# A change to a kernel

A Trainium2 kernel in raw Bass. Each change is traced through the code before it is run; then its result is given, and at the end why.

## The inputs

The reference program's inputs, by name, type and shape:

~~~text
x: float32 [6250, 128]
src: int32 [200000]
dst: int32 [200000]
edge_attr_128: float32 [200000, 128]
L0_gnn_W: float32 [128, 128]
L0_gnn_att_src: float32 [4, 32]
L0_gnn_att_dst: float32 [4, 32]
L0_gnn_bias: float32 [128]
L1_gnn_We: float32 [128, 128]
L1_gnn_be: float32 [128]
L1_gnn_W1: float32 [256, 128]
L1_gnn_b1: float32 [128]
L1_gnn_W2: float32 [128, 128]
L1_gnn_b2: float32 [128]
~~~

## The kernel

This version passes the check below. Parts that the changes do not touch are left out, as marked.

~~~python
import concourse.bass as bass
from concourse import mybir
from contextlib import ExitStack
FP32 = mybir.dt.float32
INT32 = mybir.dt.int32
BF16 = mybir.dt.bfloat16
ALU = mybir.AluOpType
ACT = mybir.ActivationFunctionType
AX = mybir.AxisListType
N = 6250
E = 200000
C = 128
# ... lines 13 to 16 left out
NP = 125
NT = N // NP
SPLIT = 112
J = 16
GE = 128 * J
NG = -(-E // GE)
# ... lines 23 to 28 stand in the diff
BIG = 1e30
FAR = 1e6
NX = 48
assert NX >= N // WIN and NX % 2 == 0
DUMMY = N
TAB = C + H + 1
TW = TAB + H
# ... lines 36 to 40 left out
ST = TAB + C
def gnn_kernel(nc, x, src, dst, attr, W, att_src, att_dst, bias0, We, be, W1, b1, W2, b2, out):
    ctx = ExitStack()
    with ctx:
        def sb(name, shape, dt=FP32):
            return ctx.enter_context(nc.sbuf_tensor(name, shape, dt))
# ... lines 47 to 50 left out
        table0 = dram("table0", [N, TAB])
        table1 = dram("table1", [N, C])
        dlogit = dram("dlogit", [NPAD, DL])
        peak = dram("peak", [NPAD, H])
        sums0 = dram("sums0", [NPAD, ST])
# ... lines 56 to 61 stand in the diff
        o = 2 * J * TAB
        AT = [big[:, o + b * J * C:o + (b + 1) * J * C].rearrange("p (j c) -> p j c", c=C) for b in range(2)]
        o += 2 * J * C
        SEL = [big[:, o + b * J * WIN:o + (b + 1) * J * WIN].rearrange("p (j w) -> p j w", w=WIN)
               for b in range(2)]
        assert o + 2 * J * WIN <= NT * ST
# ... lines 68 to 74 left out
        dsti = sb("dsti", [128, NG, J], INT32)
        dd = sb("dd", [128, NG, J])
        drel = sb("drel", [128, NG, J])
        cont = sb("cont", [128, NG, J])
        isl = sb("isl", [128, NG, J])
        cin = sb("cin", [128, NG])
        thru = sb("thru", [128, NG])
# ... lines 82 to 88 left out
        before = sb("before", [128, NG])
# ... lines 90 to 100 left out
        ident = sb("ident", [128, 128])
# ... lines 102 to 105 left out
        wcat = sb("wcat", [128, TW])
# ... lines 107 to 114 left out
        bes = sb("bes", [128, 1])
        beb = sb("beb", [128, 128])
# ... lines 117 to 121 left out
        stat = sb("stat", [128, NT, 6])
        lnw = sb("lnw", [128, 4, NT])
        rstd = sb("rstd", [128, NT])
        nmr = sb("nmr", [128, NT])
        epsc = sb("epsc", [128, 1])
        rden = sb("rden", [128, NT, H])
        hb = [sb(f"hb{b}", [128, 2, 128]) for b in range(2)]
        hT = [sb(f"hT{b}", [128, 2, 128]) for b in range(2)]
# ... lines 130 to 171 left out
        pv = [bank(f"pv{b}") for b in range(2)]
        pa = [bank(f"pa{b}") for b in range(2)]
        pt = [bank(f"pt{b}") for b in range(2)]
# ... lines 175 to 182 left out
        sumV = [pv[b][:, 0:TAB] for b in range(2)]
        sumA = [pv[b][:, TAB:ST] for b in range(2)]
        sums = [pv[b][:, 0:ST] for b in range(2)]
        finT = pa[1][:, 0:2 * C]
        finY = pa[1][:, 256:256 + C]
        ptH = [pt[b][:, :].bitcast(BF16) for b in range(2)]
        wps = pm[:, 400:400 + H * J].rearrange("p (j c) -> p j c", c=H)
        S = {}
        def s(name):
# ... lines 192 to 200 stand in the diff
            mnew_b nu_b node_b fd_b fold_b sttr stcp look lin_b lre_b zs_b zm_b w_b wp_b vw_b am_b vm_b
            ms_b mt_b merged
            sum_in den_r o_n o_b o_r x1_done ln2 y_ready tab1_done tab1_out zpad
            ext ext_cols ext_mm ext_done drx_b drx2_b rank_b sp_turn tab0_out dl_done sum1_out newton fin x1_f xw_load nmr_f h_f ftr_f ht_f ym_f y_f xb_f xb_out y_out gaps fin_turn zt_f zu_f zy_f zo_f xr_load z_out thru_c selh_b pkf_b pr_b pk1_b pk2_b mgs_b sh0_b sr_b sh1_b sh2_b lks_b dl thru4_b chain beb_done i20 i21 g20 g21 sel2 vm2 z_load z_add z_store g2_started
# ... lines 205 to 208 left out
        def nodes(ap, width_from, width_to):
            return ap[0:N, width_from:width_to].rearrange("(p t) c -> p t c", t=NT)
        def after(eng, sm, n, lag=0):
            if isinstance(n, int) and n - lag < 0:
                return
            eng.wait_ge(sm, n + (1 - lag))
        def after_dma(eng, sm, count):
            if isinstance(count, int) and count <= 0:
                return
            eng.wait_ge(sm, count * 16)
        def pairs(eng, body, first, count, peel_last=False):
            lo = first
            if first == 0:
                for b in range(2):
                    body(b, b, 0)
                lo = 1
            hi = first + count - (1 if peel_last else 0)
            with eng.Fori(lo, hi) as it:
                for b in range(2):
                    body(it * 2 + b, b, it)
            if peel_last:
                for b in range(2):
                    body(2 * hi + b, b, hi)
# ... lines 232 to 235 left out
            with eng.Fori(NG // 2, NG // 2 + NX // 2) as it:
                for b in range(2):
                    body(it * 2 + b, b, it)
        def extra(eng, what, n, most):
# ... lines 240 to 247 stand in the diff
                sp.dma_start(attm[h * F:(h + 1) * F, h:h + 1],
                             att_src[h, :].rearrange("(f a) -> f a", a=1)).then_inc(s("consts_in"), 16)
                sp.dma_start(attm[h * F:(h + 1) * F, H + 1 + h:H + 2 + h],
                             att_dst[h, :].rearrange("(f a) -> f a", a=1)).then_inc(s("consts_in"), 16)
            sp.dma_start(wes[:, :], We).then_inc(s("consts_in"), 16)
            sp.dma_start(w1a[:, :], W1[0:C, :]).then_inc(s("consts_in"), 16)
            sp.dma_start(w1b[:, :], W1[C:2 * C, :]).then_inc(s("consts_in"), 16)
            sp.dma_start(w2s[:, :], W2).then_inc(s("consts_in"), 16)
            sp.dma_start(bes[:, :], be.rearrange("(p a) -> p a", a=1)).then_inc(s("consts_in"), 16)
            sp.dma_start(b1s[:, :], b1.rearrange("(p a) -> p a", a=1)).then_inc(s("consts_in"), 16)
            sp.dma_start(b0s[:, :], bias0.rearrange("(a n) -> a n", a=1).to_broadcast([128, C]))\
                .then_inc(s("consts_in"), 16)
            sp.dma_start(b2s[:, :], b2.rearrange("(a n) -> a n", a=1).to_broadcast([128, C]))\
                .then_inc(s("consts_in"), 16)
            sp.dma_start(dsti[:, 0:NG - 1, :],
                         dst[0:(NG - 1) * GE].rearrange("(g p j) -> p g j", p=128, j=J))\
                .then_inc(s("idx_dst"), 16)
            sp.dma_start(dsti[:, NG - 1, :], dst[LAST:E].rearrange("(p j) -> p j", j=J))\
                .then_inc(s("idx_dst"), 16)
            sp.wait_ge(s("pad_z"), 1)
            pads = NPAD - N
            zero = init[:, H:H + 1]
            for ap, wd in ((dlogit, DL), (peak, H), (sums0, ST), (sums1, C)):
                rows = ap[N:NPAD, :].rearrange("(p q) c -> p (q c)", p=75)
                n_el = pads // 75 * wd
                done = 0
                while done < n_el:
# ... lines 275 to 284 stand in the diff
                    sp.dma_start(nodes(ap, to, to + wd)[lo:hi], tab[lo:hi, :, frm:frm + wd])\
                        .then_inc(s("tab_out"), 16)
                sp.dma_start(nodes(sums0, C, ST)[lo:hi],
                             init[lo:hi, :].rearrange("p (a c) -> p a c", a=1).to_broadcast([hi - lo, NT, ST - C]))\
                    .then_inc(s("tab_out"), 16)
            def load_edges(n, b, it, start):
                after_dma(sp, s(f"gat{b}"), it * J)
                sp.sem_inc(s("sp_turn"), 1)
                sp.dma_start(idx[b][:, :], src[bass.DynSlice(start, GE)].rearrange("(p j) -> p j", j=J))\
                    .then_inc(s(f"idx{b}"), 16)
                after(sp, s("am_b"), n, 2)
                sp.dma_start(AT[b], attr[bass.DynSlice(start, GE), :].rearrange("(p j) c -> p j c", j=J))\
                    .then_inc(s(f"attr{b}"), 16)
            def load_peak(n, b, base):
                after_dma(sp, s("m_store"), n)
                sp.dma_start(newold[b][:, 1, :], peak[bass.DynSlice(base, WIN), :]).then_inc(s("st_load"), 16)
                sp.dma_start(node[b][:, 0:DL], dlogit[bass.DynSlice(base, WIN), :]).then_inc(s("st_load"), 16)
            def store_peak(n, b, base):
                after(sp, s("mnew_b"), n)
                sp.dma_start(peak[bass.DynSlice(base, WIN), :], newold[b][:, 0, :]).then_inc(s("m_store"), 16)
            def load_sums(n, base, is_extra=False):
# ... lines 306 to 308 left out
                sp.dma_start(state[:, :], sums0[bass.DynSlice(base, WIN), :]).then_inc(s("s_load"), 16)
                if not is_extra:
                    after(sp, s("x1_f"), n, 1)
                    sp.dma_start(fxw[:, :], x[bass.DynSlice(base, WIN), :]).then_inc(s("xw_load"), 16)
            def store_sums(n, base):
                after(sp, s("merged"), n)
                sp.dma_start(sums0[bass.DynSlice(base, WIN), :], state[:, :]).then_inc(s("s_store"), 16)
            def store_residual(n, base):
                after_dma(sp, s("xb_out"), n)
                after(sp, s("xb_f"), n)
                sp.dma_start(resid[bass.DynSlice(base, WIN), :], fxb[:, :]).then_inc(s("xb_out"), 16)
            def store_projected(n, base):
                sp.wait_ge(s("y_out"), n * 32 + 16)
                after(sp, s("y_f"), n)
                sp.dma_start(table1[bass.DynSlice(base, WIN), :], fy[:, :]).then_inc(s("y_out"), 16)
                sp.dma_start(sums1[bass.DynSlice(base, WIN), :], fy[:, :]).then_inc(s("y_out"), 16)
# ... lines 325 to 328 left out
            sp.wait_ge(s("pad_out"), 16 * PADS)
            sp.wait_ge(s("tab_out"), 16 * 8)
            def base_of(g):
                return sp.value_load(basei[0:1, bass.DynSlice(g, 1)], min_val=0, max_val=TOP)
            def item(n, b, it):
                base = base_of(n)
                load_peak(n, b, base)
                before_first = isinstance(n, int) and n == 0
# ... lines 337 to 340 left out
                if not isinstance(n, int) or n + 2 < NG - 1:
# ... lines 342 to 347 left out
                if not (isinstance(n, int) and n < 2):
# ... lines 349 to 373 left out
            with sp.If(uncovered(sp) > 0):
                extra_pairs(sp, extra_item)
                for lo, hi in ((0, SPLIT), (SPLIT, NP)):
                    sp.dma_start(allsum[lo:hi], nodes(sums0, 0, ST)[lo:hi]).then_inc(s("sum_in"), 16)
                sp.wait_ge(s("tab1_done"), 1)
                for ap, written in ((table1, "tab1_out"), (sums1, "sum1_out")):
                    for lo, hi in ((0, SPLIT), (SPLIT, NP)):
                        sp.dma_start(nodes(ap, 0, C)[lo:hi], tab[lo:hi, :, 0:C]).then_inc(s(written), 16)
# ... lines 382 to 384 left out
            def load_idx(n, b, it, start):
                after_dma(sp, s(f"g2{b}"), it * J)
                sp.sem_inc(s("sp_turn"), 1)
                sp.dma_start(idx[b][:, :], src[bass.DynSlice(start, GE)].rearrange("(p j) -> p j", j=J))\
                    .then_inc(s(f"i2{b}"), 16)
            def load_z(n, base, is_extra=False):
# ... lines 391 to 393 left out
                sp.dma_start(state[:, 0:C], sums1[bass.DynSlice(base, WIN), :]).then_inc(s("z_load"), 16)
                if not is_extra:
                    after(sp, s("zo_f"), n, 1)
                    sp.dma_start(fxw[:, :], resid[bass.DynSlice(base, WIN), :]).then_inc(s("xr_load"), 16)
            def store_z(n, base):
                after(sp, s("z_add"), n)
                sp.dma_start(sums1[bass.DynSlice(base, WIN), :], state[:, 0:C]).then_inc(s("z_store"), 16)
            for b in range(2):
                load_idx(b, b, 0, b * GE)
            def item2(n, b, it):
                if not isinstance(n, int) or n + 2 < NG - 1:
# ... lines 405 to 412 left out
                sp.dma_start(out[bass.DynSlice(base, WIN), :], fy[:, :]).then_inc(s("z_out"), 16)
# ... lines 414 to 429 left out
            with sp.If(uncovered(sp) > 0):
                extra_pairs(sp, extra_item2)
                for lo, hi in ((0, SPLIT), (SPLIT, NP)):
                    sp.dma_start(zin[lo:hi], nodes(sums1, 0, C)[lo:hi]).then_inc(s("z_in"), 16)
                sp.wait_ge(s("zc_o"), NT)
                for lo, hi in ((0, SPLIT), (SPLIT, NP)):
                    sp.dma_start(nodes(out, 0, C)[lo:hi], tab[lo:hi, :, 0:C]).then_inc(s("out_w"), 16)
                sp.wait_ge(s("out_w"), 32)
                sp.sem_inc(s("sp_turn"), 1)
# ... lines 439 to 444 stand in the diff
            pool.wait_ge(s("pool_c"), 3)
            pool.iota(iotaf[:, :], [[1, 128]], base=0, channel_multiplier=0,
                      allow_small_or_imprecise_dtypes=True).then_inc(s("pad_z"), 1)
# ... lines 448 to 451 left out
            tiles = [(ident, 0, 1, [[-1, 128]]), (shp, 1, 1, [[-1, 128]]), (shn, -1, 1, [[-1, 128]]),
                     (pick[0], 0, 1, [[0, 128]]), (pick[1], -127, 1, [[0, 128]]), (pick[2], -DUP, 1, [[0, 128]])]
# ... lines 454 to 457 left out
            pool.memset(tails[:, :], -BIG).then_inc(s("pool_c"), 1)
            pool.wait_ge(s("pool_c"), 12)
            for tl, base, cm, pat in tiles:
                pool.affine_select(out=tl[:, :], in_=tl[:, :], compare_op=ALU.not_equal, fill=1.0,
                                   base=base, pattern=pat, channel_multiplier=cm).then_inc(s("pool_c"), 1)
            for c, base in ((0, 0), (1, -127)):
# ... lines 464 to 469 stand in the diff
                for j in range(J):
                    if n is not None and j % QUART == 0 and not (isinstance(n, int) and n < 2):
                        pool.wait_ge(s("vm_b"), n * 4 + (j // QUART - 7))
                        pool.sem_inc(s(started), 1)
                    pool.indirect_dma_start(
# ... lines 475 to 481 stand in the diff
            with pool.If(uncovered(pool) > 0):
                extra_pairs(pool, item)
                pool.wait_ge(s("tab1_out"), 32)
# ... lines 485 to 489 left out
            pairs(pool, item2, 0, NG // 2)
# ... lines 491 to 494 left out
        def _(act):
            def a(out_, in_, func, name, **kw):
                return nc.scalar.activation(out_, in_, func, **kw).then_inc(s(name), 1)
            act.wait_ge(s("pad_z"), 1)
            a(iotap, iotaf[:, :], ACT.Copy, "iota_p")
            act.wait_ge(s("pool_c"), 20)
            a(identH[:, :], ident[:, :], ACT.Copy, "iota_p")
            act.wait_ge(s("w_t"), 2)
            a(wT[:, :], pt[0][:, 0:128], ACT.Copy, "w_tc")
            a(weT[:, :], pt[0][:, 128:256], ACT.Copy, "w_tc")
            act.wait_ge(s("w_aux"), 3)
            a(wcat[:, C:TW], pt[1][:, 0:2 * H + 1], ACT.Copy, "w_auxc")
            a(wew[:, :], pt[1][:, 128:256], ACT.Copy, "w_auxc")
            a(bew[:, :], pt[1][:, 256:384], ACT.Copy, "w_auxc")
            def standard_deviation(k):
                act.wait_ge(s("ln_a"), k)
                a(lnw[0:NP, 1, :], lnw[0:NP, 0, :], ACT.Sqrt, "ln_sq", bias=epsc[0:NP, 0:1])
            def normalised(t, b, k, lag_name):
                a(hb[b][0:NP, 0, :], xs[0:NP, bass.DynSlice(t, 1), :].rearrange("p a c -> p (a c)"),
                  ACT.Relu, "h_ready", scale=rstd[0:NP, bass.DynSlice(t, 1)],
# ... lines 515 to 524 stand in the diff
            def evacuate_window(m):
                after(act, s("ftr_f"), m)
                a(fhT[:, :], finT, ACT.Copy, "ht_f")
            def item(n, b, it, is_extra=False):
                finish_before = not is_extra and not (isinstance(n, int) and n == 0)
# ... lines 530 to 533 left out
                if not (isinstance(n, int) and n == 0):
# ... lines 535 to 546 left out
                a(V[b][:, :, C:C + H], lre[:, :, :], ACT.Exp, "w_b")
                if finish_before:
                    evacuate_window(n - 1)
            pairs(act, item, 0, NG // 2)
# ... lines 551 to 557 stand in the diff
                  ACT.Copy, "y_ready")
            with act.If(uncovered(act) > 0):
                extra_pairs(act, lambda n, b, it: item(n, b, it, True))
                standard_deviation(2)
                act.wait_ge(s("ln_b"), 2)
                pairs(act, node1, 0, NT // 2)
            def item2(n, b, it):
                after(act, s("zt_f"), n)
                a(fhT[:, 0:C], pt[0][:, 0:WIN], ACT.Relu, "zu_f", bias=b1s[:, 0:1])
            pairs(act, item2, 0, NG // 2)
            def node2(t, b, it):
                after(act, s("zc_t"), t, 2)
                a(hb[b][0:NP, 0, :], zin[0:NP, bass.DynSlice(t, 1), :].rearrange("p a c -> p (a c)"),
                  ACT.Copy, "zc_r")
                after(act, s("zc_t"), t)
                a(hT[b][:, 0, 0:NP], pt[b][:, 0:NP], ACT.Relu, "zc_u", bias=b1s[:, 0:1])
            with act.If(uncovered(act) > 0):
                act.wait_ge(s("z_in"), 32)
                pairs(act, node2, 0, NT // 2)
        @block.tensor
        def _(pe):
            pe.wait_ge(s("pool_c"), 20)
            pe.wait_ge(s("consts_in"), 16 * CONSTS)
            nc.tensor.transpose(pt[0][:, 0:128], wcat[:, 0:C], ident[:, :]).then_inc(s("w_t"), 1)
            nc.tensor.transpose(pt[0][:, 128:256], wes[:, :], ident[:, :]).then_inc(s("w_t"), 1)
            pe.wait_ge(s("w_tc"), 2)
            nc.tensor.matmul(pt[1][:, 0:2 * H + 1], wT[:, :], attm[:, :], start=True, stop=True)\
                .then_inc(s("w_aux"), 1)
            nc.tensor.matmul(pt[1][:, 128:256], weT[:, :], w1b[:, :], start=True, stop=True)\
                .then_inc(s("w_aux"), 1)
            pe.wait_ge(s("beb_done"), 1)
# ... lines 589 to 606 stand in the diff
            nc.tensor.matmul(pa[0][:, 128:128 + NG], shn[:, :], dd[:, :, 0], start=True, stop=True)\
                .then_inc(s("shifted"), 1)
            nc.tensor.matmul(pa[0][:, 256:256 + NG - 1], pick[0][:, :], dd[:, 0:NG - 1, 0], start=True, stop=True)\
                .then_inc(s("shifted"), 1)
            nc.tensor.matmul(pa[0][:, 256 + NG - 1:256 + NG], pick[2][:, :], dd[:, NG - 1, 0:1],
                             start=True, stop=True).then_inc(s("shifted"), 1)
            nc.tensor.matmul(pa[0][:, 384:384 + NG], pick[1][:, :], dd[:, :, J - 1], start=True, stop=True)\
                .then_inc(s("shifted"), 1)
            pe.wait_ge(s("ext_cols"), 1)
            for i in range(3):
                nc.tensor.matmul(pa[1][0:1, i * 128:(i + 1) * 128], extc[:, i:i + 1], ident[:, :],
# ... lines 618 to 620 left out
            def transpose_window(m):
# ... lines 622 to 624 left out
                nc.tensor.transpose(finT[:, 0:C], fh[:, :], ident[:, :])
                nc.tensor.transpose(finT[:, C:2 * C], state[:, TAB:ST], ident[:, :]).then_inc(s("ftr_f"), 1)
# ... lines 627 to 630 left out
            def item(n, b, it, is_extra=False):
                finish_before = not is_extra and not (isinstance(n, int) and n == 0)
                def attribute_sums(lo, hi):
                    for j in range(lo, hi):
                        ins = nc.tensor.matmul(sumA[b], SEL[b][:, j, :], AT[b][:, j, :],
                                               start=(j == 0), stop=(j == J - 1))
                    return ins
                after(pe, s("thru4_b"), n)
                nc.tensor.transpose(thruP, thru4[b][:, :], ident[:, :]).then_inc(s("thruT_b"), 1)
                after(pe, s("selh_b"), n)
                for r in range(2):
                    if not (isinstance(n, int) and n == 0):
                        pe.wait_ge(s("stcp"), n * 2 + (r - 1))
                    for q in range(8):
                        ins = nc.tensor.transpose(ptH[r][:, q * 128:(q + 1) * 128],
                                                  selH[:, 8 * r + q, :], identH[:, :])
                    ins.then_inc(s("sttr"), 1)
                after(pe, s("pre1_b"), n)
                after(pe, s("thru_c"), n)
                nc.tensor.transpose(tailT, pre1[:, :, J - 1], ident[:, :]).then_inc(s("tailT_b"), 1)
                after(pe, s("tails_b"), n)
                nc.tensor.matmul(cback, tails[:, 0:128], ident[0:H, 0:H], start=True, stop=True)\
# ... lines 653 to 658 left out
                for j in range(J):
                    ins = nc.tensor.matmul(mg, selH[:, j, :], peaks[:, j, :], start=(j == 0), stop=(j == J - 1))
                ins.then_inc(s("mg_b"), 1)
# ... lines 662 to 664 left out
                for j in range(J):
                    ins = nc.tensor.matmul(lk[:, j, :], selT[:, j * 128:(j + 1) * 128], parts[b],
                                           start=True, stop=True)
                ins.then_inc(s("look"), 1)
# ... lines 669 to 671 left out
                for q in range(4):
# ... lines 673 to 675 left out
                    for j in range(q * QUART, (q + 1) * QUART):
                        ins = nc.tensor.matmul(sumV[b], SEL[b][:, j, :], V[b][:, j, :],
                                               start=(j == 0), stop=(j == J - 1))
                    ins.then_inc(s("vm_b"), 1)
            pairs(pe, item, 0, NG // 2)
# ... lines 681 to 693 stand in the diff
                nc.tensor.transpose(pt[b][:, 128:128 + NP], hb[b][0:NP, 1, :], ident[0:NP, 0:NP])\
                    .then_inc(s("h_tr"), 1)
                if not (isinstance(t, int) and t == 0):
                    project1(t - 1, 1 - b)
            with pe.If(uncovered(pe) > 0):
                extra_pairs(pe, lambda n, b, it: item(n, b, it, True))
                pairs(pe, node1, 0, NT // 2)
                project1(NT - 1, 1)
            def item2(n, b, it, is_extra=False):
# ... lines 703 to 705 left out
                for j in range(J):
                    ins = nc.tensor.matmul(pv[b][:, 0:C], SEL[b][:, j, :], V[b][:, j, 0:C],
                                           start=(j == 0), stop=(j == J - 1))
                ins.then_inc(s("vm2"), 1)
# ... lines 710 to 713 left out
                nc.tensor.transpose(pt[0][:, 0:WIN], state[:, 0:C], ident[:, :]).then_inc(s("zt_f"), 1)
# ... lines 715 to 718 left out
            pairs(pe, item2, 0, NG // 2)
            def node2(t, b, it):
                after(pe, s("zc_r"), t)
                after(pe, s("zc_u"), t, 2)
                nc.tensor.transpose(pt[b][:, 0:NP], hb[b][0:NP, 0, :], ident[0:NP, 0:NP]).then_inc(s("zc_t"), 1)
                after(pe, s("zc_u"), t)
                after(pe, s("zc_o"), t, 2)
                nc.tensor.matmul(pv[b][0:NP, 0:C], hT[b][:, 0, 0:NP], w2s[:, :], start=True, stop=True)\
                    .then_inc(s("zc_m"), 1)
            with pe.If(uncovered(pe) > 0):
                extra_pairs(pe, lambda n, b, it: item2(n, b, it, True))
                pairs(pe, node2, 0, NT // 2)
        @block.vector
        def _(dve):
            v = nc.vector
            count = [0]
            def link(ins):
                count[0] += 1
                ins.then_inc(s("chain"), 1)
# ... lines 738 to 746 stand in the diff
                w0, w1, w2, w3 = (lnw[0:NP, i, :] for i in range(4))
                link(v.tensor_tensor(w2, m_e, m_o, ALU.subtract))
                link(v.tensor_tensor(w2, w2, w2, ALU.mult))
                link(v.tensor_tensor(w3, q_e, q_o, ALU.add))
                link(v.tensor_scalar(w2, w2, 0.25, None, ALU.mult))
                v.scalar_tensor_tensor(out=w0, in0=w3, scalar=1.0 / C, in1=w2, op0=ALU.mult,
                                       op1=ALU.add).then_inc(s("ln_a"), 1)
                dve.wait_ge(s("ln_a"), k)
                link(v.tensor_tensor(w3, m_e, m_o, ALU.add))
                dve.wait_ge(s("ln_sq"), k)
# ... lines 757 to 778 stand in the diff
            v.tensor_copy(dp[0], dl).then_inc(s("dl"), 1)
            dve.wait_ge(s("dl"), 2)
            v.tensor_tensor(dres[0:NP, :, :], dl, dp[0], ALU.subtract).then_inc(s("dl"), 1)
            dve.wait_ge(s("dl"), 3)
# ... lines 783 to 791 stand in the diff
            prev, nxt = pa[0][:, 0:NG], pa[0][:, 128:128 + NG]
            v.tensor_scalar(basei[0:1, :], pa[0][0:1, 256:256 + NG], float(TOP), None, ALU.min)\
                .then_inc(s("base_i"), 1)
# ... lines 795 to 817 stand in the diff
                dve.wait_ge(s("ext"), ext_count[0])
            ext_count = [0]
            dve.wait_ge(s("rank_b"), 3)
            shift_by = WIN.bit_length() - 1
            assert 1 << shift_by == WIN
            estep(v.tensor_tensor(spani[:, :], lasts[:, :], firsts[:, :], ALU.subtract))
            estep(v.tensor_scalar(spani[:, :], spani[:, :], shift_by, None, ALU.arith_shift_right))
            estep(v.tensor_copy(wins[:, :], spani[:, :]))
            estep(v.tensor_tensor_scan(upto[:, :], onef[:, :], wins[:, :], 0.0, ALU.mult, ALU.add))
            estep(v.tensor_scalar(before[:, :], upto[:, :], rank[:, 0:1], None, ALU.is_le))
            estep(v.tensor_reduce(extc[:, 0:1], before[:, :], AX.X, ALU.add))
            estep(v.tensor_tensor(extw[:, :], before[:, :], wins[:, :], ALU.mult))
            estep(v.tensor_reduce(extc[:, 3:4], extw[:, :], AX.X, ALU.add))
            estep(v.tensor_scalar(extw[:, :], iotaf[:, 0:NG], extc[:, 0:1], None, ALU.is_equal))
            estep(v.tensor_tensor(extw[:, :], extw[:, :], firsts[:, :], ALU.mult))
            estep(v.tensor_reduce(extc[:, 4:5], extw[:, :], AX.X, ALU.add))
            estep(v.tensor_tensor(extc[:, 3:4], rank[:, :], extc[:, 3:4], ALU.subtract))
            estep(v.tensor_scalar(extc[:, 3:4], extc[:, 3:4], 1.0, float(WIN), ALU.add, ALU.mult))
            estep(v.tensor_tensor(extc[:, 1:2], extc[:, 4:5], extc[:, 3:4], ALU.add))
            estep(v.tensor_scalar(extc[:, 5:6], extc[:, 0:1], NG - 0.5, None, ALU.is_lt))
            estep(v.tensor_tensor(extc[:, 0:1], extc[:, 0:1], extc[:, 5:6], ALU.mult))
            estep(v.tensor_scalar(extc[:, 1:2], extc[:, 1:2], float(DUMMY), extc[:, 5:6], ALU.subtract, ALU.mult))
            estep(v.tensor_scalar(extc[:, 1:2], extc[:, 1:2], float(DUMMY), None, ALU.add))
            estep(v.tensor_scalar(extc[:, 2:3], extc[:, 0:1], float(GE), float(LAST), ALU.mult, ALU.min))
            v.tensor_scalar(extd[:, :], ident[:, :], extc[:, 1:2], None, ALU.mult).then_inc(s("ext_cols"), 1)
# ... lines 843 to 846 left out
            estep(v.tensor_tensor(extw[0:1, 0:NG - 1], firsts[0:1, 1:NG], firsts[0:1, 0:NG - 1], ALU.subtract))
# ... lines 848 to 850 left out
            estep(v.tensor_scalar(flag[0:1, 2:3], firsts[0:1, NG - 1:NG], -1.0, float(TOP), ALU.mult, ALU.add))
# ... lines 852 to 854 left out
            dve.wait_ge(s("iota_p"), 1)
            def select(n, b, name, extra_group=None, fetched=None):
                if extra_group is None:
                    at = drel[:, bass.DynSlice(n, 1), :].rearrange("p a (j c) -> p (a j) c", c=1)
                else:
                    v.tensor_scalar(drx[b][:, :], dd[:, bass.DynSlice(extra_group, 1), :]
                                    .rearrange("p a j -> p (a j)"), extb[:, bass.DynSlice(n - NG, 1)], None,
                                    ALU.subtract).then_inc(s(fetched), 1)
                    dve.wait_ge(s(fetched), n - (NG - 1))
                    at = drx[b][:, :].rearrange("p (j c) -> p j c", c=1)
                v.tensor_tensor(SEL[b], iotap.rearrange("p (a w) -> p a w", a=1).to_broadcast([128, J, WIN]),
                                at.to_broadcast([128, J, WIN]), ALU.is_equal).then_inc(s(name), 1)
            def split(n, full, rest, part, sems, meanwhile):
# ... lines 868 to 872 left out
                v.tensor_tensor(rest, full, part[0], ALU.subtract).then_inc(s(s_rest), 1)
# ... lines 874 to 878 left out
                v.tensor_tensor(part[2], rest, part[1], ALU.subtract).then_inc(s(s_part[2]), 1)
            def rescale_state(n, b):
# ... lines 881 to 883 left out
                v.tensor_tensor(st4, st4, fold[b][:, :].rearrange("p (h a) -> p h a", a=1)
                                .to_broadcast([128, H, F]), ALU.mult).then_inc(s("ms_b"), 1)
                v.tensor_tensor(state[:, C:C + H], state[:, C:C + H], fold[b][:, :], ALU.mult)\
# ... lines 887 to 895 left out
            def finish_weights(m):
# ... lines 897 to 899 left out
                v.tensor_copy(fdeg[:, :], state[:, TAB - 1:TAB]).then_inc(s("fin"), 1)
# ... lines 901 to 914 left out
            def finish_stats(m):
                after(dve, s("x1_f"), m)
                v.bn_stats(fst[:, :], fx[:, :]).then_inc(s("fin"), 1)
# ... lines 918 to 931 left out
            def finish_guess(m):
                done(m, 8)
                v.tensor_scalar(fy0[:, :].bitcast(INT32), fy1[:, :].bitcast(INT32), -1.0, float(MAGIC),
                                ALU.mult, ALU.add).then_inc(s("fin"), 1)
            def newton_square(m, r):
                done(m, 9 + 3 * r)
                v.scalar_tensor_tensor(out=fy1[:, :], in0=fy0[:, :], scalar=fve[:, 0:1], in1=fy0[:, :],
                                       op0=ALU.mult, op1=ALU.mult).then_inc(s("fin"), 1)
            def newton_factor(m, r):
                done(m, 10 + 3 * r)
                v.tensor_scalar(fy1[:, :], fy1[:, :], -0.5, 1.5, ALU.mult, ALU.add).then_inc(s("fin"), 1)
            def newton_step(m, r):
                done(m, 11 + 3 * r)
                v.tensor_tensor(fy0[:, :], fy0[:, :], fy1[:, :], ALU.mult).then_inc(s("fin"), 1)
            def finish_shift(m):
                done(m, 18)
                v.scalar_tensor_tensor(out=fnm[:, :], in0=fmv[:, 0:1], scalar=-1.0, in1=fy0[:, :],
                                       op0=ALU.mult, op1=ALU.mult).then_inc(s("nmr_f"), 1)
            def finish_projection(m):
                after(dve, s("ym_f"), m)
                dve.wait_ge(s("y_out"), m * 32 + 16)
                v.scalar_tensor_tensor(out=fy[:, :], in0=bew[:, :], scalar=fdeg[:, 0:1], in1=finY,
                                       op0=ALU.mult, op1=ALU.add).then_inc(s("y_f"), 1)
            def item(n, b, it, g=None):
                is_extra = g is not None
                first = is_extra or (isinstance(n, int) and n == 0)
# ... lines 958 to 1003 left out
                v.tensor_tensor(pkf[:, :, :], pre2[:, :, :].rearrange("p h j -> p j h"),
                                last.to_broadcast([128, J, H]), ALU.mult).then_inc(s("pkf_b"), 1)
# ... lines 1006 to 1027 left out
                v.tensor_tensor(nu[:, :].rearrange("p (a h) -> p a h", h=H), newold[b][:, :, :],
                                node[b][:, 0:H].rearrange("p (a h) -> p a h", a=1).to_broadcast([128, 2, H]),
# ... lines 1030 to 1032 left out
                v.scalar_tensor_tensor(out=node[b][:, SH:SH + 2 * H], in0=nu[:, :], scalar=SLOPE, in1=nu[:, :],
                                       op0=ALU.mult, op1=ALU.max).then_inc(s("node_b"), 1)
# ... lines 1035 to 1040 left out
                v.tensor_tensor(fd[:, :], node[b][:, SH + H:SH + 2 * H], node[b][:, SH:SH + H], ALU.subtract)\
# ... lines 1042 to 1051 left out
                v.scalar_tensor_tensor(out=lre[:, :, :], in0=lin[:, :, :], scalar=SLOPE, in1=lin[:, :, :],
                                       op0=ALU.mult, op1=ALU.max).then_inc(s("lre_b"), 1)
                after(dve, s("lre_b"), n)
                v.tensor_tensor(lin[:, :, :], lre[:, :, :], lks[:, :, H:2 * H], ALU.subtract)\
# ... lines 1056 to 1059 left out
                for q in range(4):
                    js = slice(q * QUART, (q + 1) * QUART)
                    v4 = V[b][:, js, 0:C].rearrange("p j (h f) -> p j h f", f=F)
                    v.tensor_tensor(v4, v4, wps[:, js, :].rearrange("p j (h a) -> p j h a", a=1)
                                    .to_broadcast([128, QUART, H, F]), ALU.mult).then_inc(s("vw_b"), 1)
# ... lines 1065 to 1067 left out
            pairs(dve, item, 0, NG // 2)
# ... lines 1069 to 1081 left out
            with dve.If(uncovered(dve) > 0):
# ... lines 1083 to 1085 left out
                link(v.reciprocal(rden[0:NP, :, :], dn))
                for h in range(H):
                    part = allsum[0:NP, :, h * F:(h + 1) * F]
                    link(v.tensor_tensor(part, part, rden[0:NP, :, h:h + 1].to_broadcast([NP, NT, F]), ALU.mult))
                full = allsum[0:NP, :, 0:C]
                link(v.tensor_tensor(full, full, b0s[0:NP, :].rearrange("p (a c) -> p a c", a=1)
# ... lines 1092 to 1112 stand in the diff
            def item2(n, b, it, g=None):
                after(dve, s("vm2"), n, 2)
                select(n, b, "sel2", g, "drx2_b")
                dve.wait_ge(s("z_load"), n * 16 + 16)
                after(dve, s("vm2"), n)
                v.tensor_tensor(state[:, 0:C], state[:, 0:C], pv[b][:, 0:C], ALU.add).then_inc(s("z_add"), 1)
# ... lines 1119 to 1124 left out
            pairs(dve, item2, 0, NG // 2)
            def node2(t, b, it):
                after(dve, s("zc_m"), t)
                v.tensor_tensor(row(tab, t, 0, C), pv[b][0:NP, 0:C], row(xs, t, 0, C), ALU.add)\
                    .then_inc(s("zc_o"), 1)
            with dve.If(uncovered(dve) > 0):
                extra_pairs(dve, lambda n, b, it: item2(n, b, it, extra(dve, 0, n, NG - 1)))
                dve.wait_ge(s("b2add"), 1)
                pairs(dve, node2, 0, NT // 2)
CONSTS = 1 + 2 * H + 4 + 2 + 2
# ... lines 1135 to 1154 left out
~~~

## The check

Each version is built for the chip and then run in the instruction-level simulator with its race detector on. The run must end, and the outputs must be finite and agree with the reference within bounds. A version can fail by a data race, a semaphore race, a deadlock, NaN or inf, wrong values, a read of memory that it has not written, or a refusal by the build. The simulator fills memory that was never written with NaN and refuses most reads of bytes that still belong to an earlier tile.

## Change 1, to the kernel above

~~~diff
--- before.py
+++ after.py
@@ -23,6 +23,11 @@
 LAST = E - GE
 DUP = (NG * GE - E) // J
 assert DUP * J == NG * GE - E and NG % 2 == 0 and NP * NT == N
+NQ = NT // 2
+assert NT % 2 == 0 and NQ % 2 == 1
+X_CHUNKS = ((0, 10), (10, 30), (30, NT))
+TAB_CHUNKS = 5
+assert NQ % TAB_CHUNKS == 0
 WIN = 128
 TOP = N - WIN
 NPAD = N + 150
@@ -56,6 +61,7 @@
         sums1 = dram("sums1", [NPAD, C])
         resid = dram("resid", [N, C])
         xs = sb("xs", [128, NT, C])
+        unit = sb("unit", [128, TW])
         tab = sb("tab", [128, NT, TW])
         big = sb("big", [128, NT * ST])
         V = [big[:, b * J * TAB:(b + 1) * J * TAB].rearrange("p (j c) -> p j c", c=TAB) for b in range(2)]
@@ -192,9 +198,9 @@
             if name not in S:
                 S[name] = sem(name)
             return S[name]
-        names = """x_in idx_dst consts_in ones_done ident_done iota_p
+        names = """x_in0 x_in1 x_in2 unit_z split_dd pmasks idx_dst consts_in ones_done ident_done iota_p
             pool_c w_t w_tc w_aux w_auxc prep d_f shifted masks drel_done base_i
-            stats ln_a ln_sq ln_b h_ready h_tr h_trc h_mm h_ev tab_done pad_z tab_out pad_out
+            stats ln_a ln_sq ln_b h_ready h_tr h_trc h_mm h_ev pad_z tab_out pad_out
             idx0 idx1 gat0 gat1 attr0 attr1 g_started
             st_load m_store s_load s_store
             sel_b cont_b log_b pre1_b tailT_b thruT_b tails_b cback_b carry_b pre2_b pk_b pkl_b mg_b pen_b
@@ -240,8 +246,10 @@
             return eng.value_load(extrow[what][0:1, bass.DynSlice(n - NG, 1)], min_val=0, max_val=most)
         @block.sync
         def _(sp):
-            for lo, hi in ((0, SPLIT), (SPLIT, NP)):
-                sp.dma_start(xs[lo:hi, :, :], nodes(x, 0, C)[lo:hi]).then_inc(s("x_in"), 16)
+            for i, (first, end) in enumerate(X_CHUNKS):
+                for lo, hi in ((0, SPLIT), (SPLIT, NP)):
+                    sp.dma_start(xs[lo:hi, first:end, :], nodes(x, 0, C)[lo:hi, first:end, :])\
+                        .then_inc(s(f"x_in{i}"), 16)
             sp.wait_ge(s("prep"), 1)
             sp.dma_start(wcat[:, 0:C], W).then_inc(s("consts_in"), 16)
             for h in range(H):
@@ -275,10 +283,14 @@
                     k = min(n_el - done, ST - C - H)
                     sp.dma_start(rows[:, done:done + k], init[0:75, H:H + k]).then_inc(s("pad_out"), 16)
                     done += k
-            sp.wait_ge(s("tab_done"), 1)
-            for lo, hi in ((0, SPLIT), (SPLIT, NP)):
-                sp.dma_start(nodes(table0, 0, TAB)[lo:hi], tab[lo:hi, :, 0:TAB]).then_inc(s("tab0_out"), 16)
+            for i in range(TAB_CHUNKS):
+                sp.wait_ge(s("h_ev"), NQ // TAB_CHUNKS * (i + 1))
+                ts = slice(NT // TAB_CHUNKS * i, NT // TAB_CHUNKS * (i + 1))
+                for lo, hi in ((0, SPLIT), (SPLIT, NP)):
+                    sp.dma_start(nodes(table0, 0, TAB)[lo:hi, ts, :], tab[lo:hi, ts, 0:TAB])\
+                        .then_inc(s("tab0_out"), 16)
             sp.wait_ge(s("dl_done"), 1)
+            sp.wait_ge(s("tab0_out"), 32 * TAB_CHUNKS)
             for lo, hi in ((0, SPLIT), (SPLIT, NP)):
                 sp.dma_start(nodes(dlogit, 0, DL)[lo:hi], dlog[lo:hi, :, :]).then_inc(s("tab_out"), 16)
                 for ap, to, frm, wd in ((peak, 0, C, H), (sums0, 0, 0, C)):
@@ -439,6 +451,9 @@
         @block.gpsimd
         def _(pool):
             pool.memset(attm[:, :], 0.0).then_inc(s("prep"), 1)
+            pool.memset(unit[:, 0:TAB - 1], 0.0).then_inc(s("unit_z"), 1)
+            pool.memset(unit[:, TAB - 1:TAB], 1.0).then_inc(s("unit_z"), 1)
+            pool.memset(unit[:, TAB:TW], 0.0).then_inc(s("unit_z"), 1)
             pool.memset(wcat[:, C:TW], 0.0).then_inc(s("pool_c"), 1)
             pool.memset(init[:, 0:H], 1.0).then_inc(s("pool_c"), 1)
             pool.memset(init[:, H:ST - C], 0.0).then_inc(s("pool_c"), 1)
@@ -464,6 +479,23 @@
                 pool.affine_select(out=edgefix[:, c:c + 1], in_=edgefix[:, c:c + 1], compare_op=ALU.not_equal,
                                    fill=-1.0, base=base, pattern=[[0, 1]], channel_multiplier=1)\
                     .then_inc(s("pool_c"), 1)
+            pool.wait_ge(s("consts_in"), 16 * CONSTS)
+            nc.gpsimd.tensor_copy(beb[:, :], bes[:, 0:1].to_broadcast([128, 128])).then_inc(s("beb_done"), 1)
+            pool.wait_ge(s("idx_dst"), 32)
+            nc.gpsimd.tensor_copy(dd[:, :, :], dsti[:, :, :]).then_inc(s("split_dd"), 1)
+            pool.wait_ge(s("split_dd"), 1)
+            nc.gpsimd.tensor_scalar(dd[0:DUP, NG - 1, :], dd[0:DUP, NG - 1, :], FAR, None, ALU.add)\
+                .then_inc(s("d_f"), 2)
+            pool.wait_ge(s("d_f"), 2)
+            nc.gpsimd.tensor_tensor(isl[:, :, 0:J - 1], dd[:, :, 1:J], dd[:, :, 0:J - 1], ALU.subtract)\
+                .then_inc(s("pmasks"), 1)
+            pool.memset(cont[:, :, 0:1], -BIG).then_inc(s("pmasks"), 1)
+            pool.wait_ge(s("pmasks"), 2)
+            nc.gpsimd.tensor_scalar(cont[:, :, 1:J], isl[:, :, 0:J - 1], 1.0, -BIG, ALU.min, ALU.mult)\
+                .then_inc(s("pmasks"), 1)
+            pool.wait_ge(s("pmasks"), 3)
+            nc.gpsimd.tensor_scalar(isl[:, :, 0:J - 1], isl[:, :, 0:J - 1], 1.0, None, ALU.min)\
+                .then_inc(s("pmasks"), 1)
             def gather(b, it, rows, table, gat, ix, started, n=None):
                 pool.wait_ge(s(f"{ix}{b}"), it * 16 + 16)
                 pool.sem_inc(s(started), 1)
@@ -475,7 +507,7 @@
                         out=V[b][:, j, 0:rows], out_offset=None, in_=table,
                         in_offset=bass.IndirectOffsetOnAxis(ap=idx[b][:, j:j + 1], axis=0))\
                         .then_inc(s(f"{gat}{b}"), 16)
-            pool.wait_ge(s("tab0_out"), 32)
+            pool.wait_ge(s("tab0_out"), 32 * TAB_CHUNKS)
             def item(n, b, it):
                 gather(b, it, TAB, table0, "gat", "idx", "g_started", n)
             pairs(pool, item, 0, NG // 2)
@@ -515,10 +547,16 @@
                   bias=nmr[0:NP, bass.DynSlice(t, 1)])
             standard_deviation(1)
             act.wait_ge(s("ln_b"), 1)
-            def node0(t, b, it):
-                after(act, s("h_tr"), t, 2)
-                normalised(t, b, 0, None)
-            pairs(act, node0, 0, NT // 2)
+            def node0(q, b, it):
+                after(act, s("h_tr"), q, 2)
+                for i in range(2):
+                    ins = nc.scalar.activation(
+                        hb[b][0:NP, i, :], xs[0:NP, bass.DynSlice(q * 2 + i, 1), :].rearrange("p a c -> p (a c)"),
+                        ACT.Relu, scale=rstd[0:NP, bass.DynSlice(q * 2 + i, 1)],
+                        bias=nmr[0:NP, bass.DynSlice(q * 2 + i, 1)])
+                ins.then_inc(s("h_ready"), 1)
+            pairs(act, node0, 0, NQ // 2)
+            node0(NQ - 1, 0, NQ // 2)
             def normalise_window(m):
                 after(act, s("nmr_f"), m)
                 a(fh[:, :], fx[:, :], ACT.Relu, "h_f", scale=fy0[:, 0:1], bias=fnm[:, 0:1])
@@ -551,7 +589,7 @@
             normalise_window(NG - 1)
             evacuate_window(NG - 1)
             def node1(t, b, it):
-                n = t + NT
+                n = t + NQ
                 act.wait_ge(s("h_tr"), n - 1)
                 normalised(t, b, 1, None)
                 a(hb[b][0:NP, 1, :], allsum[0:NP, bass.DynSlice(t, 1), TAB:ST].rearrange("p a c -> p (a c)"),
@@ -589,18 +627,24 @@
             nc.tensor.matmul(pt[1][:, 256:384], beb[:, :], w1b[:, :], start=True, stop=True)\
                 .then_inc(s("w_aux"), 1)
             pe.wait_ge(s("w_auxc"), 3)
-            def project0(t, b):
-                after(pe, s("h_trc"), t)
-                nc.tensor.matmul(pv[b][0:NP, 0:TW], hT[b][:, 0, 0:NP], wcat[:, :], start=True, stop=True)\
-                    .then_inc(s("h_mm"), 1)
-            def node0(t, b, it):
-                after(pe, s("h_ready"), t)
-                after(pe, s("h_trc"), t, 2)
-                nc.tensor.transpose(pt[b][:, 0:NP], hb[b][0:NP, 0, :], ident[0:NP, 0:NP]).then_inc(s("h_tr"), 1)
-                if not (isinstance(t, int) and t == 0):
-                    project0(t - 1, 1 - b)
-            pairs(pe, node0, 0, NT // 2)
-            project0(NT - 1, 1)
+            def project0(q, b):
+                after(pe, s("h_trc"), q)
+                for i in range(2):
+                    ins = nc.tensor.matmul(pv[b][0:NP, i * TW:(i + 1) * TW], hT[b][:, i, 0:NP], wcat[:, :],
+                                           start=True, stop=True)
+                ins.then_inc(s("h_mm"), 1)
+            def node0(q, b, it):
+                after(pe, s("h_ready"), q)
+                after(pe, s("h_trc"), q, 2)
+                for i in range(2):
+                    ins = nc.tensor.transpose(pt[b][:, i * 128:i * 128 + NP], hb[b][0:NP, i, :],
+                                              ident[0:NP, 0:NP])
+                ins.then_inc(s("h_tr"), 1)
+                if not (isinstance(q, int) and q == 0):
+                    project0(q - 1, 1 - b)
+            pairs(pe, node0, 0, NQ // 2)
+            node0(NQ - 1, 0, NQ // 2)
+            project0(NQ - 1, 0)
             pe.wait_ge(s("d_f"), 2)
             nc.tensor.matmul(pa[0][:, 0:NG], shp[:, :], dd[:, :, J - 1], start=True, stop=True)\
                 .then_inc(s("shifted"), 1)
@@ -681,13 +725,13 @@
             transpose_window(NG - 1)
             project_window(NG - 1)
             def project1(t, b):
-                pe.wait_ge(s("h_trc"), t + (NT + 1))
+                pe.wait_ge(s("h_trc"), t + (NQ + 1))
                 nc.tensor.matmul(pv[b][0:NP, 0:C], hT[b][:, 0, 0:NP], w1a[:, :], start=True, stop=False)
                 nc.tensor.matmul(pv[b][0:NP, 0:C], hT[b][:, 1, 0:NP], wew[:, :], start=False, stop=True)\
                     .then_inc(s("h_mm"), 1)
             def node1(t, b, it):
                 after(pe, s("y_ready"), t)
-                n = t + NT
+                n = t + NQ
                 pe.wait_ge(s("h_ready"), n + 1)
                 pe.wait_ge(s("h_trc"), n - 1)
                 nc.tensor.transpose(pt[b][:, 0:NP], hb[b][0:NP, 0, :], ident[0:NP, 0:NP])
@@ -738,9 +782,12 @@
                 dve.wait_ge(s("chain"), count[0])
             def row(t3, t, lo, hi):
                 return t3[0:NP, bass.DynSlice(t, 1), lo:hi].rearrange("p a c -> p (a c)")
-            def layernorm(k, off):
-                for t in range(NT):
-                    v.bn_stats(stat[0:NP, t, :], xs[0:NP, t, :]).then_inc(s("stats"), 1)
+            def layernorm(k):
+                for i, (first, end) in enumerate(X_CHUNKS):
+                    if k == 1:
+                        dve.wait_ge(s(f"x_in{i}"), 32)
+                    for t in range(first, end):
+                        v.bn_stats(stat[0:NP, t, :], xs[0:NP, t, :]).then_inc(s("stats"), 1)
                 dve.wait_ge(s("stats"), k * NT)
                 m_e, q_e = stat[0:NP, :, 1], stat[0:NP, :, 2]
                 m_o, q_o = stat[0:NP, :, 4], stat[0:NP, :, 5]
@@ -757,22 +804,25 @@
                 link(v.reciprocal(rstd[0:NP, :], w1))
                 v.scalar_tensor_tensor(out=nmr[0:NP, :], in0=w3, scalar=-0.5, in1=rstd[0:NP, :],
                                        op0=ALU.mult, op1=ALU.mult).then_inc(s("ln_b"), 1)
-            dve.wait_ge(s("consts_in"), 16 * CONSTS)
-            v.tensor_copy(beb[:, :], bes[:, 0:1].to_broadcast([128, 128])).then_inc(s("beb_done"), 1)
-            dve.wait_ge(s("x_in"), 32)
-            layernorm(1, 0)
-            def result0(t, b):
-                after(dve, s("h_mm"), t)
-                v.tensor_copy(row(tab, t, 0, TW), pv[b][0:NP, 0:TW]).then_inc(s("h_ev"), 1)
-            def node0(t, b, it):
-                after(dve, s("h_tr"), t)
-                v.tensor_copy(hT[b][:, 0, 0:NP], pt[b][:, 0:NP]).then_inc(s("h_trc"), 1)
-                if not (isinstance(t, int) and t == 0):
-                    result0(t - 1, 1 - b)
-            pairs(dve, node0, 0, NT // 2)
-            result0(NT - 1, 1)
-            dve.wait_ge(s("h_ev"), NT)
-            v.memset(tab[0:NP, :, TAB - 1:TAB], 1.0).then_inc(s("tab_done"), 1)
+            layernorm(1)
+            dve.wait_ge(s("unit_z"), 3)
+            def result0(q, b):
+                after(dve, s("h_mm"), q)
+                v.tensor_tensor(tab[0:NP, bass.DynSlice(q * 2, 2), :],
+                                pv[b][0:NP, 0:2 * TW].rearrange("p (a c) -> p a c", a=2),
+                                unit[0:NP, :].rearrange("p (a c) -> p a c", a=1).to_broadcast([NP, 2, TW]),
+                                ALU.add).then_inc(s("h_ev"), 1)
+            def transposed(b):
+                return pt[b][:, 0:256].rearrange("p (a c) -> p a c", a=2)[:, :, 0:NP]
+            def node0(q, b, it):
+                after(dve, s("h_tr"), q)
+                v.tensor_copy(hT[b][:, :, 0:NP], transposed(b)).then_inc(s("h_trc"), 1)
+                if not (isinstance(q, int) and q == 0):
+                    result0(q - 1, 1 - b)
+            pairs(dve, node0, 0, NQ // 2)
+            node0(NQ - 1, 0, NQ // 2)
+            result0(NQ - 1, 0)
+            dve.wait_ge(s("h_ev"), NQ)
             dl = tab[0:NP, :, TAB:TW]
             dp = [dlog[0:NP, :, H:DL].bitcast(BF16)[:, :, k * H:(k + 1) * H] for k in range(NK)]
             v.tensor_copy(dlog[0:NP, :, 0:H], dl).then_inc(s("dl"), 1)
@@ -783,9 +833,6 @@
             v.tensor_copy(dp[1], dres[0:NP, :, :]).then_inc(s("dl"), 1)
             dve.wait_ge(s("dl"), 4)
             v.tensor_tensor(dp[2], dres[0:NP, :, :], dp[1], ALU.subtract).then_inc(s("dl_done"), 1)
-            dve.wait_ge(s("idx_dst"), 32)
-            link(v.tensor_copy(dd[:, :, :], dsti[:, :, :]))
-            v.tensor_scalar(dd[0:DUP, NG - 1, :], dd[0:DUP, NG - 1, :], FAR, None, ALU.add).then_inc(s("d_f"), 2)
             dve.wait_ge(s("d_f"), 2)
             dve.wait_ge(s("shifted"), 5)
             dve.wait_ge(s("pool_c"), 20)
@@ -795,23 +842,19 @@
             v.tensor_scalar(firsts[:, :], pa[0][:, 256:256 + NG], float(TOP), None, ALU.min)\
                 .then_inc(s("masks"), 1)
             v.tensor_copy(lasts[:, :], pa[0][:, 384:384 + NG]).then_inc(s("masks"), 1)
-            v.tensor_tensor(isl[:, :, 0:J - 1], dd[:, :, 0:J - 1], dd[:, :, 1:J], ALU.not_equal)\
-                .then_inc(s("masks"), 1)
             v.scalar_tensor_tensor(out=isl[:, :, J - 1], in0=nxt, scalar=edgefix[:, 1:2], in1=dd[:, :, J - 1],
                                    op0=ALU.add, op1=ALU.not_equal).then_inc(s("masks"), 1)
-            v.tensor_tensor(cont[:, :, 1:J], dd[:, :, 0:J - 1], dd[:, :, 1:J], ALU.not_equal)\
-                .then_inc(s("masks"), 1)
-            v.memset(cont[:, :, 0:1], 1.0).then_inc(s("masks"), 1)
             v.scalar_tensor_tensor(out=cin[:, :], in0=prev, scalar=edgefix[:, 0:1], in1=dd[:, :, 0],
                                    op0=ALU.add, op1=ALU.not_equal).then_inc(s("masks"), 1)
             v.scalar_tensor_tensor(out=thru[:, :], in0=prev, scalar=edgefix[:, 0:1], in1=dd[:, :, J - 1],
                                    op0=ALU.add, op1=ALU.not_equal).then_inc(s("masks"), 1)
-            dve.wait_ge(s("masks"), 8)
-            for m in (cont[:, :, :], cin[:, :], thru[:, :]):
+            dve.wait_ge(s("masks"), 5)
+            for m in (cin[:, :], thru[:, :]):
                 v.tensor_scalar(m, m, -BIG, None, ALU.mult).then_inc(s("masks"), 1)
             v.tensor_tensor(drel[:, :, :], dd[:, :, :], firsts[:, :].rearrange("p (g a) -> p g a", a=1)
                             .to_broadcast([128, NG, J]), ALU.subtract).then_inc(s("masks"), 1)
-            dve.wait_ge(s("masks"), 12)
+            dve.wait_ge(s("masks"), 8)
+            dve.wait_ge(s("pmasks"), 4)
             def estep(ins):
                 ins.then_inc(s("ext"), 1)
                 ext_count[0] += 1
@@ -1092,21 +1135,20 @@
                                      .to_broadcast([NP, NT, C]), ALU.add))
                 link(v.scalar_tensor_tensor(out=xs[0:NP, :, :], in0=full, scalar=0.0, in1=xs[0:NP, :, :],
                                             op0=ALU.max, op1=ALU.add))
-                layernorm(2, NT)
+                layernorm(2)
                 def result1(t, b):
-                    dve.wait_ge(s("h_mm"), t + (NT + 1))
+                    dve.wait_ge(s("h_mm"), t + (NQ + 1))
                     v.scalar_tensor_tensor(out=row(tab, t, 0, C), in0=bew[0:NP, :],
                                            scalar=row(allsum, t, TAB - 1, TAB), in1=pv[b][0:NP, 0:C],
                                            op0=ALU.mult, op1=ALU.add).then_inc(s("h_ev"), 1)
                 def node1(t, b, it):
-                    dve.wait_ge(s("h_tr"), t + (NT + 1))
-                    v.tensor_copy(hT[b][:, :, 0:NP], pt[b][:, 0:256].rearrange("p (a c) -> p a c", a=2)[:, :, 0:NP])\
-                        .then_inc(s("h_trc"), 1)
+                    dve.wait_ge(s("h_tr"), t + (NQ + 1))
+                    v.tensor_copy(hT[b][:, :, 0:NP], transposed(b)).then_inc(s("h_trc"), 1)
                     if not (isinstance(t, int) and t == 0):
                         result1(t - 1, 1 - b)
                 pairs(dve, node1, 0, NT // 2)
                 result1(NT - 1, 1)
-                dve.wait_ge(s("h_ev"), 2 * NT)
+                dve.wait_ge(s("h_ev"), NQ + NT)
                 v.tensor_copy(pen[:, :], b1s[:, :]).then_inc(s("tab1_done"), 1)
                 v.tensor_tensor(xs[0:NP, :, :], xs[0:NP, :, :], b2s[0:NP, :].rearrange("p (a c) -> p a c", a=1)
                                 .to_broadcast([NP, NT, C]), ALU.add).then_inc(s("b2add"), 1)
~~~

### Trace

**Step 1. The diff, in order.**
- Constants: NT = 50, NQ = 25, X_CHUNKS, TAB_CHUNKS = 5.
- SBUF: new `unit` [128, TW].
- Semaphores: `x_in` becomes `x_in0..2`; `unit_z`, `split_dd`, `pmasks` are new; `tab_done` is gone.
- SP: x loads in three chunks; table0 stored in five chunks on `h_ev`; a wait on `tab0_out`.
- Pool: memsets of `unit`; `beb`, `dd`, most of `isl`, all of `cont`; gather wait 32 becomes 160.
- ACT, PE, DVE `node0`: two node rows per trip (hb, pt, hT, pv); a tail trip q = 24.
- `node1`, `project1`, `result1`: offsets NT become NQ.
- DVE: chunked layernorm waits, consts wait removed, `unit` add, mask counts 8/12 become 5/8.

**Step 2. x loads.** The chunks (0,10), (10,30), (30,50) cover t = 0..49. Each gives two DMAs of 16, and DVE waits `x_in{i}` >= 32, the full count, before reading its t range. A later chunk writes other bytes of `xs`. With k = 2 there is no load to await, and `stats` still reaches k*50. ACT reads `xs` only after `ln_b`, which follows all three waits.

**Step 3. Trips of node0.** `pairs(..., 0, 12)` runs q = 0, 1, then it = 1..11 gives q = 2..23, then `node0(24, 0, 12)`. Rows are 2q and 2q+1, the last being 48 and 49. `DynSlice(q * 2, 2)` ends at 50, which fits.
- hb: ACT at q waits `h_tr` >= q-1, so the transposes of q-2 on the same b are done. Only the second ACTIVATE increments. ACT has a strict FIFO queue, so `h_ready` covers both writes.
- pt: PE at q waits `h_trc` >= q-1, the copy of q-2. It writes columns 0..124 and 128..252; `transposed(b)` reads exactly those.
- hT: the DVE copy at q waits `h_tr` >= q+1; PE issued `project0(q-2)` in trip q-1, before those transposes, and matmuls complete in program order.
- pv: `project0(q)` waits `h_trc` >= q+1. DVE issued `result0(q-2)` in trip q-1, before copy q, on a strict FIFO queue. At q = 24, `result0(22)` precedes copy 24.

**Step 4. Bank size and bits.** wcat's C:TW takes 2H+1 columns, so TW = C+2H+1. SEL/V sums and TAB use the same H; the bank already holds ST = 2C+H+1 columns. Two rows need 2C+4H+2, which is 3H+1 more than ST. `pm[:, 400:400+H*J]` within 512 columns gives H <= 7, so 2*TW <= 286. Each matmul has start=True and stop=True on its own columns. The second clears bits, but the first has no later addend, so nothing is lost.

**Step 5. Does column TAB-1 become one?** `attm` is zeroed, then only columns 0..H-1 and H+1.. are loaded. Column H stays zero, so wcat column C+H = TAB-1 is zero. `unit` holds 0 in 0:TAB-1, 1 at TAB-1, 0 after. The sum replaces the removed memset. DVE waits `unit_z` >= 3 first. The operands are one PSUM and one SBUF, both starting at partition 0, with shape [125, 2, TW] throughout.

**Step 6. table0 stores.** Waits on `h_ev` are 5, 10, 15, 20, 25. Five q are ten t, and `ts` is 10i to 10i+10, matching. Ten DMAs make 160 = 32*5, which both SP and Pool await. DVE writes only later rows of `tab` meanwhile. `tab_out` still gets 2 + 4 + 2 = 8 DMAs. `dl` is read after `h_ev` >= 25.

**Step 7. Waits lost with the beb block.** DVE no longer waits `consts_in`, yet later reads b0s and b1s. PE waits 16*CONSTS, then signals `w_aux`; ACT waits `w_aux` >= 3 before `ln_sq`; DVE waits `ln_sq` inside layernorm(1). The chain restores the order, and `bew` is covered by it too. PE's third auxiliary matmul waits `beb_done`, now incremented by Pool.

**Step 8. Can the early Pool waits lock?** SP issues consts after `prep` and dsti before its `pad_z` wait. Pool gives `prep` first and `pad_z` before its consts wait. PE's `pool_c` >= 20 comes from Pool before that point. No cycle appears.

**Step 9. Pool chain for dd.** Copy int32 to fp32, wait `split_dd` 1, add FAR to 44 partitions (DUP = 704/16), `d_f` += 2, wait 2. The Trainium skill's GPSIMD page warns that cross-core reads need a wait between Pool instructions; each dependent one here has one. PE and DVE both wait `d_f` >= 2 before reading `dd`. The operands are all SBUF, so Pool may touch them.

**Step 10. Mask values.** `isl` = dd[j+1] - dd[j], then min with 1. That equals not_equal only for an ascending dst. The code's `lasts - firsts` windows, `firsts` differences and first/last picks already assume sorted groups; FAR is added to whole rows, so differences there stay exact. cont[1:J] = min(diff,1) * -BIG gives 0 or -BIG, and the first column is -BIG, as 1.0 * -BIG was. The in-place min waits `pmasks` >= 3, after the cont read.

**Step 11. isl shared by two engines.** DVE writes `isl[:, :, J - 1]` while Pool may write `0:J-1`. Do they overlap? Elements are interleaved but distinct. The passing SP code already stores `sums0` columns 0:C and C:ST by unordered DMAs in the same interleaved way, so footprints are evidently not compared as one span. Later readers on DVE follow `pmasks` >= 4.

**Step 12. masks counts.** Before 8: firsts, lasts, two isl, two cont, cin, thru. Now firsts, lasts, isl, cin, thru = 5; plus two multiplies and drel = 8. A hidden wait on 12 elsewhere cannot be seen.

**Step 13. node1 offsets.** NQ is odd, so t = 0 reuses b = 0, last used at q = 24. ACT waits `h_tr` >= t+24 = 24, which covers only q = 23. Is hb[0] raced? ACT has meanwhile run `item`, whose inputs come from PE instructions issued after the node0 tail, so q = 24's transposes are done. PE's `h_trc` >= 24 for pt[0] is likewise overtaken by signals such as `selh_b`. At t = 2, ACT needs 26, meaning t = 0 done. `project1` and `result1` need t+26, the first being 26 after 25 node0 counts. The final `h_ev` is 25+50 = 75, matching NQ+NT. At t = 49 the DVE wait is `h_tr` >= 75, reached.

**Step 14. Weighing.** `unit` adds under 600 bytes per partition, and the printed semaphore names number about 150 of the 256 on the core, of which some are reserved. No fault was found. The riskiest new access is ACT's first node1 write to hb[0], closed by the item loop's waits on later PE work; next is the interleaved `isl`, closed by disjoint elements and `dve.wait_ge(s("pmasks"), 4)`. The forecast is that the version will pass, with the residual risk in unseen lines and the race detector's treatment of interleaved footprints.

Verdict before the run: it passes the check (chance of passing: 84 in 100).

### Result

The version passed the check.

## Why change 1 passed

A near version deadlocked:

~~~text
DeadlockException: Deadlock detected!
simulate(): machine quiescent with 21 timeline(s) still parked — deadlock:
  core 0 I-1403: parked on SemWait { wait: SyncWait { sync_type: semaphore, id: 198, ant_name: Some("tab0_out"), wait_mode: sem_ge_imm, wait_value: Some(160), wait_reg: None }, receive_overhead_ns: 8 }
  core 0 I-2179: parked on SemWait { wait: SyncWait { sync_type: semaphore, id: 114, ant_name: Some("w_aux"), wait_mode: sem_ge_imm, wait_value: Some(3), wait_reg: None }, receive_overhead_ns: 8 }
[cut]
~~~

From that version to this one:

~~~diff
--- before.py
+++ after.py
@@ -480,4 +480,6 @@
                                    fill=-1.0, base=base, pattern=[[0, 1]], channel_multiplier=1)\
                     .then_inc(s("pool_c"), 1)
+            pool.wait_ge(s("consts_in"), 16 * CONSTS)
+            nc.gpsimd.tensor_copy(beb[:, :], bes[:, 0:1].to_broadcast([128, 128])).then_inc(s("beb_done"), 1)
             pool.wait_ge(s("idx_dst"), 32)
             nc.gpsimd.tensor_copy(dd[:, :, :], dsti[:, :, :]).then_inc(s("split_dd"), 1)
@@ -804,6 +806,4 @@
                                        op0=ALU.mult, op1=ALU.mult).then_inc(s("ln_b"), 1)
             layernorm(1)
-            dve.wait_ge(s("consts_in"), 16 * CONSTS)
-            v.tensor_copy(beb[:, :], bes[:, 0:1].to_broadcast([128, 128])).then_inc(s("beb_done"), 1)
             dve.wait_ge(s("unit_z"), 3)
             def result0(q, b):
~~~

The easiest place to break was the start-up chain around `beb`. In `layernorm(1)` DVE waits on `ln_sq`. ACT gives it only after `act.wait_ge(s("w_aux"), 3)`. PE gives the third `w_aux` only after `pe.wait_ge(s("beb_done"), 1)`. So the copy that increments `beb_done` must not stand behind `layernorm(1)` on DVE.

Here Pool does it: `nc.gpsimd.tensor_copy(beb[:, :], ...)` after its `consts_in` wait. Pool has already given `prep`, `pad_z` and the printed `pool_c` increments, and SP needs only `prep` before it issues the constants. Nothing Pool awaits there comes from DVE or ACT.

The near version placed the copy on DVE directly after `layernorm(1)`, which closes the ring DVE, ACT, PE, DVE. Its message shows a wait for `w_aux` at 3, likely ACT's. The wait for `tab0_out` at 160 is likely Pool's before the gathers: with no `h_ev`, SP stores no chunk of `table0`. DVE's and PE's own waits are not in the printed part of the message.

The kernel before the change had the copy on DVE too, but ahead of `layernorm(1, 0)`, and that order protected it. The rule, that a queue cannot reach an increment behind its own unmet wait, comes from the code; the message confirms the stall.

On a chip. No chip run of this version is shown, and a pass in the simulator leaves that open.

The trace in hindsight. The forecast was right. Step 7 decided it: it traced `beb_done`, `w_aux` and `ln_sq` and saw that Pool now makes the first. Step 8 then cleared Pool's and SP's waits, though neither step said that the same chain becomes a ring if DVE copies `beb` after the layernorm, and step 14 ranked other places as riskiest.

Recounted: 44 partitions, 160 for `tab0_out`, 8 stores on `tab_out`, 75 for `h_ev`, 148 printed names.

Step 11 rested on a guess about how footprints are compared; the pass settles for the simulator that the interleaved `isl` writes raise no race. Step 12's doubt about a hidden `masks` wait is settled the same way, for the paths that ran. Step 13 leaned on left-out lines for `selh_b`.

To carry over. When a small set-up copy moves to another engine or past a block that waits, follow its semaphore through every engine to that block's own waits, and check that the copy does not stand behind a wait that depends on it.
